# A change to a kernel

A Trainium2 kernel in Tile for eight cores. Each change is traced through the code before it is run; then its result is given, and at the end why.

## The reference

~~~python
import numpy as np
import jax
import jax.numpy as jnp
def _softmax(x, axis=-1):
    return jax.nn.softmax(x, axis=axis)
def _gelu(x):
    return jax.nn.gelu(x, approximate=True)
def _silu(x):
    return jax.nn.silu(x)
def _sigmoid(x):
    return jax.nn.sigmoid(x)
def _layernorm(x, axis=-1, eps=1e-05):
    m = jnp.mean(x, axis=axis, keepdims=True)
    v = jnp.var(x, axis=axis, keepdims=True)
    return (x - m) / jnp.sqrt(v + eps)
def _scatter_add(tgt, idx, src, axis=0):
    return tgt.at[idx].add(src)
def _segment_sum(src, seg, n):
    return jax.ops.segment_sum(src, seg, n)
kernel_name = 'mk_adaln_d1_jaxref_r4_f33fa8'
def setup_float32(seed: int=0):
    np.random.seed(seed)
    _w = jnp.asarray
    def _L0_attn_setup():
        import jax, jax.numpy as jnp
        import numpy as np
        B, T, C, H = (4, 1024, 512, 16)
        Dh = C // H
        def _feature_map(x):
            return jax.nn.elu(x) + 1.0
        key = jax.random.key(0)
        ks = jax.random.split(key, 7)
        s = 0.02
        return {'x': jax.random.normal(ks[0], (B, T, C), dtype=jnp.float32), 'cos': jax.random.uniform(ks[1], (T, Dh), dtype=jnp.float32), 'sin': jax.random.uniform(ks[2], (T, Dh), dtype=jnp.float32), 'Wq': jax.random.normal(ks[3], (C, C), dtype=jnp.float32) * s, 'Wk': jax.random.normal(ks[4], (C, C), dtype=jnp.float32) * s, 'Wv': jax.random.normal(ks[5], (C, C), dtype=jnp.float32) * s, 'Wo': jax.random.normal(ks[6], (C, C), dtype=jnp.float32) * s}
    _L0_attn_in = _L0_attn_setup()
    def _L0_ffn_setup():
        import jax, jax.numpy as jnp
        import numpy as np
        IN_F, OUT_F = (512, 512)
        N_EXPERTS, RANK, TOP_K = (8, 128, 2)
        key = jax.random.key(0)
        k_x, k_r, k_a, k_b = jax.random.split(key, 4)
        hidden_states = jax.random.normal(k_x, (4, 1024, IN_F), dtype=jnp.float32)
        router_w = jax.random.normal(k_r, (IN_F, N_EXPERTS), dtype=jnp.float32) * IN_F ** (-0.5)
        Wa = jax.random.normal(k_a, (N_EXPERTS, IN_F, RANK), dtype=jnp.float32) * IN_F ** (-0.5)
        Wb = jax.random.normal(k_b, (N_EXPERTS, RANK, OUT_F), dtype=jnp.float32) * RANK ** (-0.5)
        return {'hidden_states': hidden_states, 'router_w': router_w, 'Wa': Wa, 'Wb': Wb}
    _L0_ffn_in = _L0_ffn_setup()
    _L0_c = _w((lambda *s: np.random.randn(*s).astype(np.float32) * 0.05)(2, 512))
    _L0_wmod = _w((lambda *s: np.random.randn(*s).astype(np.float32) * 0.05)(512, 6 * 512) * 512 ** (-0.5))
    _d = {'L0_attn_x': _L0_attn_in['x'], 'L0_attn_cos': _L0_attn_in['cos'], 'L0_attn_sin': _L0_attn_in['sin'], 'L0_attn_Wq': _L0_attn_in['Wq'], 'L0_attn_Wk': _L0_attn_in['Wk'], 'L0_attn_Wv': _L0_attn_in['Wv'], 'L0_attn_Wo': _L0_attn_in['Wo'], 'L0_ffn_router_w': _L0_ffn_in['router_w'], 'L0_ffn_Wa': _L0_ffn_in['Wa'], 'L0_ffn_Wb': _L0_ffn_in['Wb'], 'L0_c': _L0_c, 'L0_wmod': _L0_wmod}
    _x0 = _d['L0_attn_x']
    _d['L0_attn_x'] = jax.random.normal(jax.random.fold_in(jax.random.key(0), 1), (2, 1024, 512), dtype=_x0.dtype)
    del _x0
    return _d
def reference_float32(L0_attn_x, L0_attn_cos, L0_attn_sin, L0_attn_Wq, L0_attn_Wk, L0_attn_Wv, L0_attn_Wo, L0_ffn_router_w, L0_ffn_Wa, L0_ffn_Wb, L0_c, L0_wmod):
    def _L0_attn_ref(x, cos, sin, Wq, Wk, Wv, Wo):
        import jax, jax.numpy as jnp
        import numpy as np
        B, T, C, H = (4, 1024, 512, 16)
        Dh = C // H
        def _feature_map(x):
            return jax.nn.elu(x) + 1.0
        b, t, c = x.shape
        h, dh = (H, c // H)
        def proj(W):
            y = jnp.einsum('btc,oc->bto', x, W)
            return y.reshape(b, t, h, dh).transpose(0, 2, 1, 3)
        q = _feature_map(proj(Wq))
        k = _feature_map(proj(Wk))
        v = proj(Wv)
        kv = jnp.einsum('bhtd,bhte->bhde', k, v)
        z = 1.0 / (jnp.einsum('bhtd,bhd->bht', q, k.sum(axis=2)) + 1e-06)
        out = jnp.einsum('bhtd,bhde,bht->bhte', q, kv, z)
        out = out.transpose(0, 2, 1, 3).reshape(b, t, c)
        return jnp.einsum('btc,oc->bto', out, Wo)
    def _L0_ffn_ref(hidden_states, router_w, Wa, Wb):
        import jax, jax.numpy as jnp
        import numpy as np
        IN_F, OUT_F = (512, 512)
        N_EXPERTS, RANK, TOP_K = (8, 128, 2)
        B, S, D = hidden_states.shape
        x = hidden_states.reshape(-1, D)
        norm = jnp.maximum(jnp.linalg.norm(x, axis=-1, keepdims=True), 1e-12)
        router_logits = x / norm @ router_w
        routing_weights = jax.nn.softmax(router_logits.astype(jnp.float32), axis=-1)
        rw, selected_experts = jax.lax.top_k(routing_weights, TOP_K)
        rw = rw / jnp.sum(rw, axis=-1, keepdims=True)
        rw = rw.astype(hidden_states.dtype)
        combine = jnp.sum(jax.nn.one_hot(selected_experts, N_EXPERTS, dtype=rw.dtype) * rw[..., None], axis=1)
        out = jnp.zeros((x.shape[0], OUT_F), dtype=hidden_states.dtype)
        for e in range(N_EXPERTS):
            out = out + combine[:, e, None] * (x @ Wa[e] @ Wb[e])
        return out.reshape(B, S, OUT_F)
    x = L0_attn_x
    mod = (_silu(L0_c) @ L0_wmod).reshape(L0_c.shape[0], 6, 1, -1)
    sa, ca, ga, sb, cb, gb = (mod[:, 0], mod[:, 1], mod[:, 2], mod[:, 3], mod[:, 4], mod[:, 5])
    ga = (2 * (ga >= 0) - 1) * jnp.maximum(jnp.abs(ga), 0.25)
    gb = (2 * (gb >= 0) - 1) * jnp.maximum(jnp.abs(gb), 0.25)
    h = _layernorm(x, axis=-1) * (1 + ca) + sa
    x = x + ga * _L0_attn_ref(h, L0_attn_cos, L0_attn_sin, L0_attn_Wq, L0_attn_Wk, L0_attn_Wv, L0_attn_Wo)
    h = _layernorm(x, axis=-1) * (1 + cb) + sb
    x = x + gb * _L0_ffn_ref(h, L0_ffn_router_w, L0_ffn_Wa, L0_ffn_Wb)
    return x
_drawn_inputs = setup_float32
def setup_float32(seed=0):
    import zlib
    import numpy as np
    out = dict(_drawn_inputs(seed))
    spreads = {}
    factors = {'L0_attn_Wq': 8.0, 'L0_attn_Wk': 8.0, 'L0_attn_Wv': 6.904, 'L0_attn_Wo': 7.57}
    for name, (base, spread) in spreads.items():
        noise = np.random.default_rng([zlib.crc32(name.encode()), seed]).standard_normal(out[name].shape)
        drawn = base * np.exp(spread * noise) if base else spread * noise
        out[name] = jnp.asarray(drawn.astype(out[name].dtype))
    for name, factor in factors.items():
        out[name] = (out[name] * factor).astype(out[name].dtype)
    return out
def setup_inputs():
    return {k: jnp.asarray(v).astype(jnp.bfloat16) for k, v in setup_float32(0).items()}
def reference(**inputs):
    out = reference_float32(**{k: v.astype(jnp.float32) for k, v in inputs.items()})
    return jax.tree.map(lambda v: v.astype(jnp.bfloat16), out)
~~~

## The kernel

This version passes the check below.

~~~python
import numpy as np
from concourse import mybir, bass
from concourse.libnrt import PhysicalAddress, get_dma_mask_from_physical, logical_to_physical_core_id
F32 = mybir.dt.float32
BF = mybir.dt.bfloat16
ALU = mybir.AluOpType
ACT = mybir.ActivationFunctionType
NE = 8
def input_shard_spec():
    return {
        "L0_attn_x": ("core_a", ("core_b", "hbm"), None),
        "L0_wmod": (None, ("core_a", "core_b", "hbm")),
        "L0_attn_Wq": (("core_b", "hbm"), None),
        "L0_attn_Wk": (("core_b", "hbm"), None),
        "L0_attn_Wv": (("core_b", "hbm"), None),
        "L0_attn_Wo": (None, ("core_b", "hbm")),
        "L0_ffn_Wb": (("core_b", "hbm"), None, None),
    }
def _phys(arm, rank):
    base = arm.logical - arm.logical % 8
    return logical_to_physical_core_id((base + rank) % 128, arm.node_id_4, trn_type="TRN2")
def _engines(src, dst, free, n):
    ok = get_dma_mask_from_physical(src, dst) & free
    es = [e for e in range(16) if ok >> e & 1][:n]
    return sum(1 << e for e in es)
def kernel(tc, ins, outs):
    nc = tc.nc
    out = outs[0].rearrange("b t f -> (b t) f")
    pid = nc.sync.partition_id()
    from contextlib import ExitStack
    PE, DVE, AC, POOL, SP = (nc.tensor, nc.vector, nc.scalar, nc.gpsimd, nc.sync)
    with ExitStack() as st:
        sb = st.enter_context(tc.sbuf_pool(name="sb", bufs=1))
        wk = st.enter_context(tc.sbuf_pool(name="wk", bufs=2))
        pp = st.enter_context(tc.psum_pool(name="pp", bufs=5))
        px = st.enter_context(tc.psum_pool(name="px", bufs=1))
        E = mybir.EngineType
        def ps(shape, dt=F32):
            return pp.tile(shape, dt, name="ps", tag="ps")
        c2 = sb.tile([2, 512], BF, name="c2")
        xt = [sb.tile([128, 512], BF, name=f"xt{t}") for t in range(2)]
        wm = sb.tile([128, 4, 384], BF, name="wm")
        Ws = {nm: sb.tile([128, 512], BF, name="Ws" + nm) for nm in "kvq"}
        Ws["o"] = sb.tile([128, 4, 128], BF, name="Wso")
        WTs = {nm: sb.tile([128, 512], BF, name="WTs" + nm) for nm in "kvqo"}
        WT = {nm: sb.tile([128, 4, 512], BF, name="WT" + nm) for nm in "kvqo"}
        rw = sb.tile([128, 4, 8], BF, name="rw")
        wbs = sb.tile([128, 2, 512], BF, name="wbs")
        wbgs = sb.tile([128, 2, 512], BF, name="wbgs")
        wa = [sb.tile([128, 4, 128], BF, name=f"wa{e}") for e in range(8)]
        wbg = sb.tile([128, 4, 2, 512], BF, name="wbg")
        mall = sb.tile([128, 24], F32, name="mall")
        kvall = sb.tile([128, 4, 132], BF, name="kvall")
        recv = [sb.tile([128, 8, 256], BF, name=f"recv{i}") for i in range(4)]
        x1 = [[px.tile([128, 512], F32, name="x1a")], [px.tile([128, 256], F32, name=f"x1b{h}") for h in range(2)]]
        st.enter_context(tc.manual_schedule(engines={E.PE, E.DVE, E.Activation, E.SP, E.Pool}))
        def load_w(nm):
            src = ins["L0_attn_W" + nm]
            return SP.dma_start(out=Ws[nm][:], in_=src.rearrange("(n p) f -> p n f", p=128) if nm == "o" else src[:, :])
        def after(inst, other):
            tc.add_manual_dep(inst.ins, other.ins.name, mybir.DependencyInfo(mybir.DependencyClass.Sync, mybir.DependencyReason.DATA), reason="dma order")
        load_w("k")
        SP.dma_start(out=c2[:], in_=ins["L0_c"][:, :])
        xsrc = ins["L0_attn_x"][0].rearrange("(n p) f -> n p f", p=128)
        SP.dma_start(out=xt[0][:], in_=xsrc[0])
        SP.dma_start(out=wm[:], in_=ins["L0_wmod"].rearrange("(n p) f -> p n f", p=128))
        SP.dma_start(out=xt[1][:], in_=xsrc[1])
        load_w("v")
        ident = sb.tile([128, 128], BF, name="ident")
        POOL.memset(ident[:], 0.0)
        POOL.affine_select(
            out=ident[:], in_=ident[:], compare_op=ALU.not_equal, fill=1.0, base=0,
            pattern=[[-1, 128]], channel_multiplier=1)
        warm = sb.tile([128, 1], F32, name="warm")
        DVE.memset(warm[:], 0.0)
        AC.activation(warm[:], warm[:], ACT.Exp)
        ones = sb.tile([128, 1], BF, name="ones")
        DVE.memset(ones[:], 1.0)
        mhalf = sb.tile([128, 2], F32, name="mhalf")
        DVE.memset(mhalf[:], -0.5)
        va = [sb.tile([128, 16, 33], BF, name=f"va{t}") for t in range(2)]
        for t in range(2):
            DVE.memset(va[t][:, :, 32:33], 1.0)
        hmask = sb.tile([128, 4], F32, name="hmask")
        DVE.memset(hmask[:], 0.0)
        for hb in range(4):
            DVE.memset(hmask[32 * hb:32 * hb + 32, hb:hb + 1], 1.0)
        bdn = [sb.tile([128, 2, 4, 32], BF, name=f"bdn{i}") for i in range(2)]
        bdd = sb.tile([128, 4, 4], BF, name="bdd")
        def warmup(n):
            for _ in range(n):
                PE.matmul(x1[0][0][:, 0:128], ident[:], ident[:], start=True, stop=True)
        def warmup2(n):
            if n:
                p = ps([128, 128])
                for _ in range(n):
                    PE.matmul(p[:], ident[:], ident[:], start=True, stop=True)
        cc = st.enter_context(tc.collective(
            replica_groups=[list(range(8))],
            shared_outs=[mall[:], kvall[:], recv[0][:], recv[1][:], recv[2][:], recv[3][:], wbg[:]] + [WT[nm][:] for nm in "kvqo"], sems=15))
        s_mod, s_kv, s_wb, *rest = cc.sems
        s_w = dict(zip("kvqo", rest[:4]))
        s_o = rest[4:]
        def share(arm, src, slot, sem):
            r = arm.logical % 8
            free = 0xFFFF
            transfers = []
            for q in range(4):
                dst = _phys(arm, r - r % 4 + q)
                pa = PhysicalAddress.from_phys(dst)
                m = _engines(arm.pa.phys, dst, free, 4)
                free &= ~m
                transfers.append(bass.RemoteDMATransfer(
                    dma_engine_mask=m, srcs=[src],
                    dsts=[bass.Dst(slot(r % 4), rid=arm.pa.rid, pnc=pa.pnc, write_sem=sem.sem)]))
            cc.remote_dma_fused(transfers)
        def wshare(arm, nm):
            share(arm, WTs[nm][:], lambda r: WT[nm][:, r, :], s_w[nm])
        def wtrans(nm, eng):
            pw = ps([128, 4, 128], BF)
            for n in range(4):
                src = Ws["o"][:, n, :] if nm == "o" else Ws[nm][:, n * 128:(n + 1) * 128]
                PE.transpose(pw[:, n, :], src, ident[:])
            dst = WTs[nm][:].rearrange("p (n f) -> p n f", n=4)
            if eng is DVE:
                DVE.tensor_copy(out=dst, in_=pw[:])
            else:
                return AC.copy(out=dst, in_=pw[:])
        def wrhs(nm, n):
            if nm == "o":
                return WT[nm][:, n, :]
            return WT[nm][:].rearrange("p r (n f) -> p r n f", n=4)[:, :, n, :]
        warmup(16)
        kev = wtrans("k", AC)
        after(load_w("q"), kev)
        pc = ps([128, 4, 2], BF)
        for n in range(4):
            PE.transpose(pc[:, n, :], c2[:, n * 128:(n + 1) * 128], ident[:2, :2])
        cT = sb.tile([128, 4, 2], F32, name="cT")
        DVE.tensor_copy(out=cT[:], in_=pc[:])
        th = sb.tile([128, 4, 2], F32, name="th")
        AC.activation(th[:], cT[:], ACT.Exp, scale=-1.0)
        warmup(15)
        mv = sb.tile([128, 2, 2], F32, name="mv")
        rs1 = [sb.tile([128, 1], F32, name=f"rs1{t}") for t in range(2)]
        def ln1_bn(t, h, aggr=True):
            if h == 0:
                b6l[t] = wk.tile([128, 2, 6], F32, name="b6")
            DVE.bn_stats(out=b6l[t][:, h, :], in_=xt[t][:, h * 256:(h + 1) * 256])
            if h == 1 and aggr:
                DVE.bn_aggr(out=mv[:, t, :], in_=b6l[t][:])
        b6l = [None, None]
        def ln1_rstd(t):
            POOL.tensor_scalar(out=rs1[t][:], in0=mv[:, t, 1:2], scalar1=1e-5, scalar2=None, op0=ALU.add)
            POOL.tensor_tensor(out=rs1[t][:], in0=rs1[t][:], in1=mhalf[:, 0:1], op=ALU.pow)
        ln1_bn(0, 0)
        ln1_bn(0, 1)
        DVE.tensor_scalar(out=th[:], in0=th[:], scalar1=1.0, scalar2=None, op0=ALU.add)
        DVE.reciprocal(out=th[:], in_=th[:])
        sT = sb.tile([128, 4, 2], BF, name="sT")
        DVE.tensor_tensor(out=sT[:], in0=th[:], in1=cT[:], op=ALU.mult)
        ln1_bn(1, 0)
        ln1_bn(1, 1, False)
        pm = ps([128, 3, 2])
        for i in range(3):
            for n in range(4):
                PE.matmul(pm[:, i, :], wm[:, n, i * 128:(i + 1) * 128], sT[:, n, :], start=n == 0, stop=n == 3)
        mods = sb.tile([128, 2, 4, 3], F32, name="mods")
        DVE.tensor_copy(
            out=mods[:], in_=pm[:].rearrange("p i b -> p b i").unsqueeze(2).to_broadcast([128, 2, 4, 3]))
        DVE.bn_aggr(out=mv[:, 1, :], in_=b6l[1][:])
        wtrans("v", AC)
        warmup(2)
        pt = [None, None]
        def ln1_norm(t):
            xn = wk.tile([128, 512], BF, name="xn")
            DVE.tensor_scalar(out=xn[:], in0=xt[t][:], scalar1=mv[:, t, 0:1], scalar2=rs1[t][:], op0=ALU.subtract, op1=ALU.mult)
            return xn
        def ln1_tr(t, xn):
            pt[t] = [ps([128, 2, 128], BF) for _ in range(2)]
            for n in range(4):
                PE.transpose(pt[t][n % 2][:, n // 2, :], xn[:, n * 128:(n + 1) * 128], ident[:])
        hT = [[sb.tile([128, 128], BF, name=f"hT{t}{n}") for n in range(4)] for t in range(2)]
        def hT_evac(t, ns=range(4)):
            for n in ns:
                src = pt[t][n % 2][:, n // 2, :]
                if n % 2 == 0:
                    DVE.tensor_scalar(out=hT[t][n][:], in0=src, scalar1=md[:, 4 + n:5 + n], scalar2=mall[:, n:n + 1], op0=ALU.mult, op1=ALU.add)
                else:
                    AC.activation(hT[t][n][:], src, ACT.Identity, scale=md[:, 4 + n:5 + n], bias=mall[:, n:n + 1])
        for arm in tc.SwitchCoreId([E.Pool]):
            wshare(arm, "k")
            ln1_rstd(0)
            inc = cc.remote_dma_broadcast_einops(
                mall[:], mods[:].rearrange("p b s i -> p (b s i)"), remote_sem=s_mod, rearrange="R p (S c) -> S p (R c)")
            ln1_rstd(1)
            wshare(arm, "v")
        xn0 = ln1_norm(0)
        ln1_tr(0, xn0)
        warmup(11)
        cc.wait_inc(s_mod, inc, acquire=[mall[:]])
        md = sb.tile([128, 24], F32, name="md")
        DVE.tensor_scalar(out=md[:, 4:8], in0=mall[:, 4:8], scalar1=1.0, scalar2=None, op0=ALU.add)
        hT_evac(0, (0, 1))
        hT_evac(0, (3,))
        qev = wtrans("q", AC)
        xn1 = ln1_norm(1)
        hT_evac(0, (2,))
        def elu1(dst, src, shape, nm):
            e = wk.tile(shape, BF, name="e" + nm)
            ex = AC.activation(e[:], src, ACT.Exp)
            DVE.tensor_scalar(out=e[:], in0=e[:], scalar1=1.0, scalar2=None, op0=ALU.min)
            DVE.scalar_tensor_tensor(out=dst, in0=src, scalar=1.0, in1=e[:], op0=ALU.add, op1=ALU.max)
            return ex
        kk = [sb.tile([128, 512], BF, name=f"kk{t}") for t in range(2)]
        def proj(nm, t):
            p = ps([128, 512])
            for n in range(4):
                PE.matmul(p[:], hT[t][n][:], wrhs(nm, n), start=n == 0, stop=n == 3)
            return p
        def kmul(t):
            for h in range(16):
                hb = h % 4
                PE.matmul(pkv[32 * hb:32 * hb + 32, h // 4, :], kk[t][:, h * 32:h * 32 + 32], va[t][:, h, :],
                          start=t == 0 and h < 4, stop=t == 1, tile_position=(0, 32 * hb), skip_group_check=True)
        def qproj(pq, m2, i, ts=range(2)):
            m = m2 * 2 + i
            for t in ts:
                for n in range(4):
                    PE.matmul(pq[:, i, t * 128:(t + 1) * 128], WT["q"][:, m, n * 128:(n + 1) * 128], hT[t][n][:], start=n == 0, stop=n == 3)
        def vcopy(t, pv):
            AC.copy(out=va[t][:, :, 0:32], in_=pv[:].rearrange("p (h e) -> p h e", e=32))
        cc.wait_inc(s_w["k"], 16, acquire=[WT["k"][:]])
        pk0 = ps([128, 512])
        for n in range(4):
            PE.matmul(pk0[:], hT[0][n][:], wrhs("k", n), start=n == 0, stop=n == 3)
            if n == 1:
                ln1_tr(1, xn1)
                hT_evac(1)
        for arm in tc.SwitchCoreId([E.Pool]):
            wshare(arm, "q")
        DVE.tensor_scalar(out=md[:, 16:20], in0=mall[:, 16:20], scalar1=1.0, scalar2=None, op0=ALU.add)
        g2 = mall[:].rearrange("p (a s) -> p a s", a=2)[:, :, 8:12]
        sg = sb.tile([128, 2, 4], F32, name="sg")
        ab = sb.tile([128, 2, 4], F32, name="ab")
        DVE.tensor_scalar(out=sg[:], in0=g2, scalar1=0.0, scalar2=2.0, op0=ALU.is_ge, op1=ALU.mult)
        DVE.tensor_scalar(out=sg[:], in0=sg[:], scalar1=-1.0, scalar2=None, op0=ALU.add)
        DVE.scalar_tensor_tensor(out=ab[:], in0=g2, scalar=-1.0, in1=g2, op0=ALU.mult, op1=ALU.max)
        DVE.scalar_tensor_tensor(out=md[:].rearrange("p (a s) -> p a s", a=2)[:, :, 8:12], in0=ab[:], scalar=0.25, in1=sg[:], op0=ALU.max, op1=ALU.mult)
        gbb = sb.tile([128, 4], BF, name="gbb")
        DVE.tensor_copy(out=gbb[:], in_=md[:, 20:24])
        kex = elu1(kk[0][:], pk0[:], [128, 512], "k")
        after(load_w("o"), kex)
        SP.dma_start(out=wbs[:], in_=ins["L0_ffn_Wb"].rearrange("e r o -> r e o"))
        SP.dma_start(out=rw[:], in_=ins["L0_ffn_router_w"].rearrange("(n p) e -> p n e", p=128))
        def load_wa(e):
            return SP.dma_start(out=wa[e][:], in_=ins["L0_ffn_Wa"][e].rearrange("(n p) r -> p n r", p=128))
        load_wa(0)
        pk1 = proj("k", 1)
        elu1(kk[1][:], pk1[:], [128, 512], "k")
        cc.wait_inc(s_w["v"], 16, acquire=[WT["v"][:]])
        pv0 = proj("v", 0)
        vcopy(0, pv0)
        for h in range(2):
            p = ps([128, 256])
            for n in range(4):
                PE.matmul(p[:], hT[1][n][:], WT["v"][:].rearrange("p r (n f) -> p r n f", n=4)[:, 2 * h:2 * h + 2, n, :], start=n == 0, stop=n == 3)
            dst, src = va[1][:, 8 * h:8 * h + 8, 0:32], p[:].rearrange("p (h e) -> p h e", e=32)
            if h == 0:
                AC.copy(out=dst, in_=src)
            else:
                DVE.tensor_copy(out=dst, in_=src)
        pkv = ps([128, 4, 33])
        kmul(0)
        cc.wait_inc(s_w["q"], 16, acquire=[WT["q"][:]])
        pq0 = ps([128, 2, 256])
        qproj(pq0, 0, 0, (0,))
        kmul(1)
        qproj(pq0, 0, 0, (1,))
        def wo_scale(m):
            DVE.tensor_scalar(out=Ws["o"][:, m, :], in0=Ws["o"][:, m, :], scalar1=md[:, 8 + m:9 + m], scalar2=None, op0=ALU.mult)
        wo_scale(0)
        wo_scale(1)
        kvs = sb.tile([128, 132], BF, name="kvs")
        kvev = DVE.tensor_copy(out=kvs[:], in_=pkv[:].rearrange("p j e -> p (j e)"))
        wo_scale(2)
        wo_scale(3)
        qproj(pq0, 0, 1)
        eq = [sb.tile([128, 2, 256], BF, name=f"eq{i}") for i in range(2)]
        rq = [sb.tile([128, 2, 256], BF, name=f"rq{i}") for i in range(2)]
        def qelu_a(i, pq):
            AC.activation(eq[i][:], pq[:], ACT.Exp)
            AC.activation(rq[i][:], pq[:], ACT.Relu)
        def qelu_b(i):
            DVE.tensor_scalar(out=eq[i][:], in0=eq[i][:], scalar1=1.0, scalar2=None, op0=ALU.min)
        for e in range(1, 3):
            after(load_wa(e), kvev)
        qelu_a(0, pq0)
        oev = wtrans("o", AC)
        for e in range(3, 8):
            after(load_wa(e), oev)
        qelu_b(0)
        pq1 = ps([128, 2, 256])
        qproj(pq1, 1, 0)
        qproj(pq1, 1, 1)
        qelu_a(1, pq1)
        pg = ps([128, 512])
        for n in range(4):
            PE.matmul(pg[:, n * 128:(n + 1) * 128], gbb[:, n:n + 1].to_broadcast([128, 128]), ident[:], start=True, stop=True)
        gbc = sb.tile([128, 512], BF, name="gbc")
        AC.copy(out=gbc[:], in_=pg[:])
        for arm in tc.SwitchCoreId([E.Pool]):
            share(arm, kvs[:], lambda r: kvall[:, r, :], s_kv)
            wshare(arm, "o")
            for e in range(2):
                POOL.tensor_tensor(out=wbgs[:, e, :], in0=wbs[:, e, :], in1=gbc[:], op=ALU.mult)
            share(arm, wbgs[:], lambda r: wbg[:, r], s_wb)
        cc.wait_inc(s_kv, 16, acquire=[kvall[:]])
        pks = ps([128, 4, 33])
        for r in range(4):
            PE.matmul(pks[:].rearrange("p j e -> p (j e)"), ident[:], kvall[:, r, :], start=r == 0, stop=r == 3)
        def residual(t):
            w = 512 // len(x1[t])
            for i, p in enumerate(x1[t]):
                PE.matmul(p[:], ident[:], xt[t][:, i * w:(i + 1) * w], start=True, stop=True)
        residual(0)
        def bdn_dve(i):
            DVE.tensor_tensor(out=bdn[i][:], in0=pks[:, 2 * i:2 * i + 2, 0:32].unsqueeze(2).to_broadcast([128, 2, 4, 32]),
                              in1=hmask[:].unsqueeze(1).unsqueeze(3).to_broadcast([128, 2, 4, 32]), op=ALU.mult)
        S = [dict(), dict()]
        pds = []
        def attn_den(h, add=True):
            pd = ps([128, 2, 8])
            for t in range(2):
                for j in range(2):
                    for k, q in enumerate((eq, rq)):
                        PE.matmul(pd[:, t, 4 * j:4 * j + 4], q[h][:, j, t * 128:(t + 1) * 128], bdd[:, 2 * h + j, :], start=k == 0, stop=k == 1)
            pds.append(pd)
            if add:
                attn_add(h)
        def attn_add(h):
            z = sb.tile([128, 2, 8], F32, name=f"rz{h}")
            DVE.tensor_scalar(out=z[:], in0=pds[h][:], scalar1=1e-6, scalar2=None, op0=ALU.add)
            rz.append(z)
        def attn_rz(h):
            DVE.reciprocal(out=rz[h][:], in_=rz[h][:])
        def attn_num(t, h):
            s = S[t]
            ts = slice(t * 128, (t + 1) * 128)
            p = ps([128, 2, 4, 32])
            for j in range(2):
                for k, q in enumerate((eq, rq)):
                    PE.matmul(p[:, j, :, :].rearrange("p a b -> p (a b)"), q[h][:, j, ts], bdn[h][:, j, :, :].rearrange("p a b -> p (a b)"), start=k == 0, stop=k == 1)
            s.setdefault("num", []).append(p)
        def attn_dve(t, h):
            s = S[t]
            a = wk.tile([128, 2, 128], BF, name=f"att{h}")
            DVE.tensor_tensor(out=a[:].rearrange("p j (a b) -> p j a b", b=32), in0=s["num"][h][:],
                              in1=rz[h][:, t, :].rearrange("p (j a) -> p j a", a=4).unsqueeze(3).to_broadcast([128, 2, 4, 32]), op=ALU.mult)
            s.setdefault("att", []).append(a)
        def attn_tr(t, h, eng):
            s = S[t]
            p = ps([128, 2, 128], BF)
            for i in range(2):
                PE.transpose(p[:, i, :], s["att"][h][:, i, :], ident[:])
            a = wk.tile([128, 2, 128], BF, name=f"attT{h}")
            if eng is AC:
                AC.copy(out=a[:], in_=p[:])
            else:
                DVE.tensor_copy(out=a[:], in_=p[:])
            s.setdefault("attT", []).append(a)
        def wo_pe(t, h):
            s = S[t]
            w = 512 // len(x1[t])
            for i, p in enumerate(x1[t]):
                for n in (2 * h, 2 * h + 1):
                    PE.matmul(p[:], s["attT"][h][:, n % 2, :], wrhs("o", n)[:, i * w:(i + 1) * w], start=False, stop=n == 3, skip_group_check=True)
        def ln2_bn(t, i):
            s = S[t]
            k = len(x1[t])
            if i == 0:
                s["b6"] = wk.tile([128, k, 6], F32, name=f"b6b{t}")
            DVE.bn_stats(out=s["b6"][:, i, :], in_=x1[t][i][:])
            if i == k - 1:
                s["mv"] = wk.tile([128, 2], F32, name="mvb")
                DVE.bn_aggr(out=s["mv"][:], in_=s["b6"][:])
        def ln2_stats(t):
            for i in range(len(x1[t])):
                ln2_bn(t, i)
        def ln2_center(t):
            s = S[t]
            s["xc"] = wk.tile([128, 512], BF, name="xc")
            w = 512 // len(x1[t])
            for i, p in enumerate(x1[t]):
                AC.activation(s["xc"][:, i * w:(i + 1) * w], p[:], ACT.Identity, scale=-1.0, bias=s["mv"][:, 0:1])
        def ln2_rstd(t):
            s = S[t]
            s["rs"] = wk.tile([128, 1], F32, name="rs2")
            POOL.tensor_scalar(out=s["rs"][:], in0=s["mv"][:, 1:2], scalar1=1e-5, scalar2=None, op0=ALU.add)
            POOL.tensor_tensor(out=s["rs"][:], in0=s["rs"][:], in1=mhalf[:, 0:1], op=ALU.pow)
        def ln2_diag(t, eng):
            s = S[t]
            s["dg"] = wk.tile([128, 128], BF, name="dg")
            eng.tensor_scalar(out=s["dg"][:], in0=ident[:], scalar1=s["rs"][:], scalar2=-1.0, op0=ALU.mult, op1=ALU.mult)
        def ln2_tr(t):
            s = S[t]
            s["pt2"] = [ps([128, 2, 128]) for _ in range(2)]
            for n in range(4):
                PE.matmul(s["pt2"][n // 2][:, n % 2, :], s["xc"][:, n * 128:(n + 1) * 128], s["dg"][:], start=True, stop=True)
        def h2_evac(t, i, engs=(DVE, AC)):
            s = S[t]
            if "h2" not in s:
                s["h2"] = [wk.tile([128, 2, 128], BF, name=f"h2{h}") for h in range(2)]
            if DVE in engs:
                DVE.tensor_scalar(out=s["h2"][0][:, i, :], in0=s["pt2"][0][:, i, :], scalar1=md[:, 16 + i:17 + i], scalar2=mall[:, 12 + i:13 + i], op0=ALU.mult, op1=ALU.add)
            if AC in engs:
                AC.activation(s["h2"][1][:, i, :], s["pt2"][1][:, i, :], ACT.Identity, scale=md[:, 18 + i:19 + i], bias=mall[:, 14 + i:15 + i])
        def router_pe(t):
            s = S[t]
            s["pr"] = ps([128, 136])
            for n in range(4):
                PE.matmul(s["pr"][:, 0:8], s["h2"][n // 2][:, n % 2, :], rw[:, n, :], start=n == 0, stop=n == 3)
            for n in range(4):
                PE.matmul(s["pr"][:, 8:136], s["h2"][n // 2][:, n % 2, :], s["h2"][n // 2][:, n % 2, :], start=n == 0, stop=n == 3)
        def ha_pe(t, g):
            s = S[t]
            p = ps([128, 4, 128])
            for i in range(4):
                e = g * 4 + i
                for n in range(4):
                    PE.matmul(p[:, i, :], wa[e][:, n, :], s["h2"][n // 2][:, n % 2, :], start=n == 0, stop=n == 3)
            s.setdefault("pha", []).append(p)
            s.setdefault("ha", [])
        def ha_evac(t, g):
            s = S[t]
            h = wk.tile([128, 4, 128], BF, name=f"ha{g}")
            AC.copy(out=h[:], in_=s["pha"][g][:])
            s["ha"].append(h)
        def router_a(t):
            s = S[t]
            s["ss"] = wk.tile([128, 1], F32, name="ss")
            dgm = wk.tile([128, 128], F32, name="dgm")
            DVE.scalar_tensor_tensor(out=dgm[:], in0=s["pr"][:, 8:136], scalar=1.0, in1=ident[:], op0=ALU.mult, op1=ALU.mult, accum_out=s["ss"][:])
            DVE.tensor_scalar(out=s["ss"][:], in0=s["ss"][:], scalar1=1e-24, scalar2=None, op0=ALU.max)
            s["rn"] = wk.tile([128, 1], F32, name="rn")
            POOL.tensor_tensor(out=s["rn"][:], in0=s["ss"][:], in1=mhalf[:, 0:1], op=ALU.pow)
            s["m8"] = wk.tile([128, 8], F32, name="m8")
            DVE.max(out=s["m8"][:], in_=s["pr"][:, 0:8])
            s["df"] = wk.tile([128, 8], F32, name="df")
            DVE.tensor_scalar(out=s["df"][:], in0=s["pr"][:, 0:8], scalar1=s["m8"][:, 0:1], scalar2=None, op0=ALU.subtract)
        def router_b(t):
            s = S[t]
            s["ex"] = wk.tile([128, 8], F32, name="ex")
            AC.activation(s["ex"][:], s["df"][:], ACT.Exp, scale=s["rn"][:])
        def router_c(t):
            s = S[t]
            wgt = wk.tile([128, 8], F32, name="wgt")
            sm = wk.tile([128, 1], F32, name="sm")
            DVE.scalar_tensor_tensor(out=wgt[:], in0=s["pr"][:, 0:8], scalar=s["m8"][:, 1:2], in1=s["ex"][:], op0=ALU.is_ge, op1=ALU.mult, accum_out=sm[:])
            rsm = wk.tile([128, 1], F32, name="rsm")
            DVE.reciprocal(out=rsm[:], in_=sm[:])
            s["comb"] = wk.tile([128, 8], BF, name="comb")
            DVE.tensor_scalar(out=s["comb"][:], in0=wgt[:], scalar1=rsm[:], scalar2=None, op0=ALU.mult)
        def comb_pe(t):
            s = S[t]
            s["pcb"] = []
            for g in range(2):
                p = ps([128, 4, 128])
                for i in range(4):
                    e = g * 4 + i
                    PE.matmul(p[:, i, :], s["comb"][:, e:e + 1].to_broadcast([128, 128]), ident[:], start=True, stop=True)
                s["pcb"].append(p)
        def gt_dve(t, g, k=1):
            s = S[t]
            gT = wk.tile([128, 4, 128], BF, name=f"gT{g}")
            for i in range(k):
                sl = slice(4 * i // k, 4 * (i + 1) // k)
                DVE.tensor_tensor(out=gT[:, sl, :], in0=s["pcb"][g][:, sl, :], in1=s["ha"][g][:, sl, :], op=ALU.mult)
            s.setdefault("gT", []).append(gT)
        def cb_evac(t, g):
            c = wk.tile([128, 4, 128], BF, name="cb")
            AC.copy(out=c[:], in_=S[t]["pcb"][g][:])
            S[t]["pcb"][g] = c
        def wb_pe(t, i, g, es=range(4)):
            s = S[t]
            w = 512 // len(x1[t])
            for e in [4 * g + x for x in es]:
                PE.matmul(x1[t][i][:], s["gT"][g][:, e % 4, :], wbg[:, e // 2, e % 2, i * w:(i + 1) * w], start=False, stop=e == 7, skip_group_check=True)
        pieces = [(t, slice(h * 256, h * 256 + 256)) for t in range(2) for h in range(2)]
        def o_evac(t, h, eng):
            dst = recv[2 * t + h][:, 0, :]
            src = x1[0][0][:, h * 256:(h + 1) * 256] if t == 0 else x1[1][h][:]
            if eng is AC:
                AC.copy(out=dst, in_=src)
            else:
                DVE.tensor_copy(out=dst, in_=src)
        def send(ps_):
            for arm in tc.SwitchCoreId([E.Pool]):
                r = arm.logical % 8
                for i in ps_:
                    near, far = s_o[2 * i:2 * i + 2]
                    if r == 0:
                        cc.wait_inc(near, 3 * 16, acquire=[recv[i][:, 1:4, :]])
                        cc.wait_inc(far, 4 * 8, acquire=[recv[i][:, 4:8, :]])
                    else:
                        dst = _phys(arm, 0)
                        m = _engines(arm.pa.phys, dst, 0xFFFF, 16)
                        cc.remote_dma(recv[i][:, r, :], recv[i][:, 0, :], remote_sem=near if r < 4 else far, pid=PhysicalAddress.from_phys(dst).pnc,
                                      routing_id=arm.pa.rid, dma_engine_mask=m)
            for sls in ((slice(0, 1),), (slice(1, 4), slice(4, 8))):
                for i in ps_:
                    t, cols = pieces[i]
                    on = out.rearrange("(r n p) f -> n p r f", n=2, p=128)[t]
                    for sl in sls:
                        SP.dma_start(out=on[:, sl, cols], in_=recv[i][:, sl, :], cond=pid == 0, cond_hint=True)
        cc.wait_inc(s_w["o"], 16, acquire=[WT["o"][:]])
        cc.wait_inc(s_wb, 16, acquire=[wbg[:]])
        rz = []
        DVE.tensor_tensor(out=bdd[:], in0=pks[:, :, 32:33].to_broadcast([128, 4, 4]),
                          in1=hmask[:].unsqueeze(1).to_broadcast([128, 4, 4]), op=ALU.mult)
        bdn_dve(0)
        attn_den(0, False)
        residual(1)
        qelu_b(1)
        attn_add(0)
        bdn_dve(1)
        attn_rz(0)
        attn_den(1)
        attn_num(0, 0)
        attn_num(1, 0)
        attn_dve(0, 0)
        attn_rz(1)
        attn_num(0, 1)
        attn_tr(0, 0, AC)
        attn_dve(1, 0)
        attn_num(1, 1)
        attn_dve(0, 1)
        attn_tr(1, 0, AC)
        attn_dve(1, 1)
        attn_tr(0, 1, DVE)
        wo_pe(0, 0)
        attn_tr(1, 1, AC)
        wo_pe(0, 1)
        ln2_stats(0)
        ln2_rstd(0)
        ln2_center(0)
        wo_pe(1, 0)
        wo_pe(1, 1)
        warmup2(4)
        ln2_bn(1, 0)
        ln2_bn(1, 1)
        ln2_rstd(1)
        ln2_center(1)
        ln2_diag(0, DVE)
        ln2_diag(1, POOL)
        ln2_tr(0)
        h2_evac(0, 0)
        h2_evac(0, 1)
        ln2_tr(1)
        router_pe(0)
        h2_evac(1, 0, (AC, DVE))
        h2_evac(1, 1, (AC,))
        ha_pe(0, 0)
        router_a(0)
        h2_evac(1, 1, (DVE,))
        router_b(0)
        ha_evac(0, 0)
        ha_pe(0, 1)
        router_c(0)
        ha_evac(0, 1)
        comb_pe(0)
        gt_dve(0, 0, 2)
        gt_dve(0, 1)
        router_pe(1)
        router_a(1)
        router_b(1)
        for g in range(2):
            wb_pe(0, 0, g)
        o_evac(0, 0, AC)
        o_evac(0, 1, AC)
        ha_pe(1, 0)
        ha_evac(1, 0)
        router_c(1)
        comb_pe(1)
        cb_evac(1, 1)
        gt_dve(1, 0)
        ha_pe(1, 1)
        S[1]["ha"].append(S[1]["pha"][1])
        send([0, 1])
        gt_dve(1, 1, 2)
        wb_pe(1, 0, 0)
        wb_pe(1, 1, 0, (0, 1))
        wb_pe(1, 0, 1)
        o_evac(1, 0, AC)
        wb_pe(1, 1, 0, (2, 3))
        wb_pe(1, 1, 1)
        o_evac(1, 1, AC)
        send([2, 3])
~~~

## The check

Each version is built for the chip and then run in the instruction-level simulator with its race detector on. The run must end, and the outputs must be finite and agree with the reference within bounds. A version can fail by a data race, a semaphore race, a deadlock, NaN or inf, wrong values, a read of memory that it has not written, or a refusal by the build. The simulator fills memory that was never written with NaN and refuses most reads of bytes that still belong to an earlier tile. Tile gives a tile its slot at its first write; tiles of one tag take their slots in the order in which the code first writes them, while other ready work may be reordered; a deadlock over slots is found when the kernel is built.

## Change 1, to the kernel above

~~~diff
--- before.py
+++ after.py
@@ -52,7 +52,8 @@
         mall = sb.tile([128, 24], F32, name="mall")
         kvall = sb.tile([128, 4, 132], BF, name="kvall")
         recv = [sb.tile([128, 8, 256], BF, name=f"recv{i}") for i in range(4)]
-        x1 = [[px.tile([128, 512], F32, name="x1a")], [px.tile([128, 256], F32, name=f"x1b{h}") for h in range(2)]]
+        x1a = px.tile([128, 512], F32, name="x1a")
+        x1 = [[x1a[:, 0:256], x1a[:, 256:512]], [px.tile([128, 256], F32, name=f"x1b{h}") for h in range(2)]]
         st.enter_context(tc.manual_schedule(engines={E.PE, E.DVE, E.Activation, E.SP, E.Pool}))
         def load_w(nm):
             src = ins["L0_attn_W" + nm]
@@ -89,7 +90,7 @@
         bdd = sb.tile([128, 4, 4], BF, name="bdd")
         def warmup(n):
             for _ in range(n):
-                PE.matmul(x1[0][0][:, 0:128], ident[:], ident[:], start=True, stop=True)
+                PE.matmul(x1a[:, 0:128], ident[:], ident[:], start=True, stop=True)
         def warmup2(n):
             if n:
                 p = ps([128, 128])
@@ -396,7 +397,7 @@
         def ln2_rstd(t):
             s = S[t]
             s["rs"] = wk.tile([128, 1], F32, name="rs2")
-            POOL.tensor_scalar(out=s["rs"][:], in0=s["mv"][:, 1:2], scalar1=1e-5, scalar2=None, op0=ALU.add)
+            (DVE if t == 0 else POOL).tensor_scalar(out=s["rs"][:], in0=s["mv"][:, 1:2], scalar1=1e-5, scalar2=None, op0=ALU.add)
             POOL.tensor_tensor(out=s["rs"][:], in0=s["rs"][:], in1=mhalf[:, 0:1], op=ALU.pow)
         def ln2_diag(t, eng):
             s = S[t]
@@ -404,24 +405,24 @@
             eng.tensor_scalar(out=s["dg"][:], in0=ident[:], scalar1=s["rs"][:], scalar2=-1.0, op0=ALU.mult, op1=ALU.mult)
         def ln2_tr(t):
             s = S[t]
-            s["pt2"] = [ps([128, 2, 128]) for _ in range(2)]
-            for n in range(4):
-                PE.matmul(s["pt2"][n // 2][:, n % 2, :], s["xc"][:, n * 128:(n + 1) * 128], s["dg"][:], start=True, stop=True)
+            s["pt2"] = [ps([128, 128]) for _ in range(4)] if t == 0 else [p[:, i, :] for p in [ps([128, 2, 128]) for _ in range(2)] for i in range(2)]
+            for n in (0, 2, 1, 3):
+                PE.matmul(s["pt2"][n][:], s["xc"][:, n * 128:(n + 1) * 128], s["dg"][:], start=True, stop=True)
         def h2_evac(t, i, engs=(DVE, AC)):
             s = S[t]
             if "h2" not in s:
                 s["h2"] = [wk.tile([128, 2, 128], BF, name=f"h2{h}") for h in range(2)]
             if DVE in engs:
-                DVE.tensor_scalar(out=s["h2"][0][:, i, :], in0=s["pt2"][0][:, i, :], scalar1=md[:, 16 + i:17 + i], scalar2=mall[:, 12 + i:13 + i], op0=ALU.mult, op1=ALU.add)
+                DVE.tensor_scalar(out=s["h2"][0][:, i, :], in0=s["pt2"][i][:], scalar1=md[:, 16 + i:17 + i], scalar2=mall[:, 12 + i:13 + i], op0=ALU.mult, op1=ALU.add)
             if AC in engs:
-                AC.activation(s["h2"][1][:, i, :], s["pt2"][1][:, i, :], ACT.Identity, scale=md[:, 18 + i:19 + i], bias=mall[:, 14 + i:15 + i])
+                AC.activation(s["h2"][1][:, i, :], s["pt2"][2 + i][:], ACT.Identity, scale=md[:, 18 + i:19 + i], bias=mall[:, 14 + i:15 + i])
         def router_pe(t):
             s = S[t]
             s["pr"] = ps([128, 136])
+            for n in (0, 2, 1, 3):
+                PE.matmul(s["pr"][:, 8:136], s["h2"][n // 2][:, n % 2, :], s["h2"][n // 2][:, n % 2, :], start=n == 0, stop=n == 3)
             for n in range(4):
                 PE.matmul(s["pr"][:, 0:8], s["h2"][n // 2][:, n % 2, :], rw[:, n, :], start=n == 0, stop=n == 3)
-            for n in range(4):
-                PE.matmul(s["pr"][:, 8:136], s["h2"][n // 2][:, n % 2, :], s["h2"][n // 2][:, n % 2, :], start=n == 0, stop=n == 3)
         def ha_pe(t, g):
             s = S[t]
             p = ps([128, 4, 128])
@@ -489,7 +490,7 @@
         pieces = [(t, slice(h * 256, h * 256 + 256)) for t in range(2) for h in range(2)]
         def o_evac(t, h, eng):
             dst = recv[2 * t + h][:, 0, :]
-            src = x1[0][0][:, h * 256:(h + 1) * 256] if t == 0 else x1[1][h][:]
+            src = x1[t][h][:]
             if eng is AC:
                 AC.copy(out=dst, in_=src)
             else:
@@ -541,7 +542,8 @@
         wo_pe(0, 0)
         attn_tr(1, 1, AC)
         wo_pe(0, 1)
-        ln2_stats(0)
+        ln2_bn(0, 0)
+        ln2_bn(0, 1)
         ln2_rstd(0)
         ln2_center(0)
         wo_pe(1, 0)
@@ -568,15 +570,17 @@
         ha_pe(0, 1)
         router_c(0)
         ha_evac(0, 1)
+        router_pe(1)
         comb_pe(0)
         gt_dve(0, 0, 2)
         gt_dve(0, 1)
-        router_pe(1)
         router_a(1)
         router_b(1)
-        for g in range(2):
-            wb_pe(0, 0, g)
+        wb_pe(0, 0, 0)
+        wb_pe(0, 1, 0)
+        wb_pe(0, 0, 1)
         o_evac(0, 0, AC)
+        wb_pe(0, 1, 1)
         o_evac(0, 1, AC)
         ha_pe(1, 0)
         ha_evac(1, 0)
~~~

### Trace

1. The diff, hunk by hunk.
 - `x1a = px.tile([128, 512]...)`: tile 0's accumulator stays one PSUM bank (512 fp32 = 2 KiB), but `x1[0]` becomes two column views, 0:256 and 256:512. `x1[1]` is unchanged: two tiles.
 - `warmup` writes `x1a[:, 0:128]`, the same bytes as before.
 - `ln2_rstd`: for t=0 the add of 1e-5 moves from POOL to DVE.
 - `ln2_tr`: t=0 takes four `ps` tiles, t=1 takes two with four views; the order is n = 0, 2, 1, 3.
 - `h2_evac`: reads `pt2[i]` and `pt2[2 + i]`.
 - `router_pe`: the 8:136 group comes before the 0:8 group.
 - `o_evac`: source is `x1[t][h][:]`.
 - `ln2_stats(0)` becomes `ln2_bn(0, 0)` and `ln2_bn(0, 1)`.
 - `router_pe(1)` moves ahead of `comb_pe(0)`; `wb_pe` for t=0 is split into halves, with `o_evac(0, 0, AC)` between them.

2. Views and shapes. `len(x1[0])` is now 2, so every `w = 512 // len(x1[t])` gives 256 for t=0. `residual`, `wo_pe`, `ln2_center` and `wb_pe` slice the right operand as `i * w:(i + 1) * w`, which is 0:256 and 256:512. These match the views in width and column. `ln2_bn` makes `b6` as [128, 2, 6], fills i=0 and i=1, and aggregates at `i == k - 1`, so both calls are needed and both are present. `o_evac(0, h)` reads the same columns as before. Shapes close.

3. Slots of tag `ps`. Is there a cycle, with five slots and four tiles in `ln2_tr(0)`? `px` holds three banks and `pp` five, eight in all. Before `ln2_tr(0)`, `warmup2(4)` writes W, which has no reader. Call the four tiles A0, A2, A1, A3 in write order; with W they fill five slots once the attention tiles are evacuated.
 - `ln2_tr(1)`: B0 takes W's slot, B1 takes A0's after the DVE half of `h2_evac(0, 0)`.
 - `router_pe(0)`: pr0 takes a slot of A2, freed by the ACT half of `h2_evac(0, 0)`.
 - `ha_pe(0, 0)` and `ha_pe(0, 1)` take the slots of A1 and A3, freed by `h2_evac(0, 1)`.
 - `router_pe(1)`, now earlier: pr1 needs B0's slot, freed by DVE's `h2_evac(1, 1, (DVE,))`, which stands before it and waits only on `ln2_tr(1)` and earlier DVE work.
 - `comb_pe(0)`: one tile takes B1's slot, the other pr0's, whose last reader is in `router_c(0)`, written earlier.
 - `ha_pe(1, 0)`: pha0's slot, freed by `ha_evac(0, 0)`. `comb_pe(1)`: slots of pha1 and of the first comb tile, freed by `ha_evac(0, 1)` and `gt_dve(0, 0, 2)`. `ha_pe(1, 1)`: another freed by `gt_dve(0, 1)` or `router_c(1)`.
 Every releasing instruction stands before the write that needs it, on a queue that does not wait for that write. No deadlock.

4. `ln2_tr` indices. For t=1 the comprehension `for p in [...] for i in range(2)` gives p0[0], p0[1], p1[0], p1[1], so index n is old `[n // 2][:, n % 2]`. `h2_evac` reads n = i on DVE and n = 2 + i on ACT, the same data as before. Each matmul is `start=True, stop=True`, so in t=1's shared banks the second start clears only bits, and nothing accumulates afterwards. Correct.

5. `router_pe` order. The sum of squares runs n = 0, 2, 1, 3 with start at n=0 (first) and stop at n=3 (last). The logits then run with a new start in the same bank. The 8:136 group is complete by then, and the Trainium skill's PSUM page says that a first matmul clears bits and not data. Values hold.

6. `ln2_rstd(0)`: DVE takes an SBUF input `mv` and writes `rs`; POOL then reads it. POOL touches no PSUM. Legal, and Tile orders the two engines.

7. `o_evac(0, 0, AC)` reads bank x1a while `wb_pe(0, 1, 1)` writes the other half. Can PE and ACT meet in that bank? Both are accesses to the one tile `x1a`, and Tile serializes two engines on one bank of a tensor. The read of columns 0:256 follows `wb_pe(0, 0, 1)`, which ends with e=7. No collision.

8. Accumulation in x1a. `residual(0)` is now two matmuls: `PE.matmul(p[:], ident[:], xt[t][:, i * w:(i + 1) * w], start=True, stop=True)` for i=0 and i=1. Does the second start harm the first half? By the PSUM page of the Trainium skill, a starting matmul clears the written bits of the whole 2 KiB bank over the quadrants written, whichever bytes it writes, and a later matmul without start overwrites where the bit is clear.
 - i=0: all 512 columns' bits cleared, then bits 0:256 set; data x[:, 0:256] written.
 - i=1: all 512 columns' bits cleared again, then bits 256:512 set; data x[:, 256:512] written. Columns 0:256 keep x but have clear bits.
 For t=1 the same loop is harmless, because `x1b0` and `x1b1` are separate tiles and PSUM tiles are padded to a bank.

9. Does anything set the bits of columns 0:256 again before they matter? After `residual(0)`, `warmup2` writes a `ps` tile and no `warmup` call remains. The next PE write to x1a is `wo_pe(0, 0)` with `start=False, skip_group_check=True`.
 - i=0, n=0: columns 0:256 have clear bits, so the product overwrites x and the bits are set.
 - i=0, n=1, and later n=2, n=3 in `wo_pe(0, 1)`: added.
 - i=1, n=0..3: bits are set, so everything is added to x.
 Columns 0:256 therefore hold only the gated attention output, and columns 256:512 hold x plus it.

10. Is clearing over the whole bank what the simulator does? `kmul` rests on the same rule: only `t == 0 and h < 4` start, one per quadrant on j=0, and the columns of j = 1..3 rely on that clear to overwrite a reused slot's contents. The passing kernel needs it, and the simulator is said to follow the written bits. `skip_group_check=True` on `wo_pe` and `wb_pe` leaves no group check there, and each residual matmul opens and closes its own group.

11. Size of the error. x is drawn with unit variance. For the first 128 rows of each core, x is lost from half the columns; `bn_stats` then sees a wrong mean and variance, so the router and the experts are fed wrong rows, and `o_evac(0, 0)` sends columns without the residual. All values stay finite: the variance has 1e-5 added, and the attention output is written data.

12. Weighing. Slots, shapes, operands and bank sharing close in steps 2 to 7. The one fault is in steps 8 and 9: the second `start=True` in bank x1a makes `wo_pe(0, 0)` overwrite the residual in columns 0:256. PE writes land in issue order, so this happens on every schedule, with no error on the way. The forecast is finite but wrong values.

Verdict before the run: it gives wrong values (chance of passing: 4 in 100).

### Result

The version gave wrong values.

~~~text
AssertionError: relative error 5.077162e-01 > 2e-2
assert 0.5077162056313252 < 0.02
~~~

## Trying a fix

Steps 8 and 9 found it: the relative error 5.077162e-01 against 2e-2 fits x lost from columns 0:256 of `x1a`. A repair can write both halves of the residual after one clear; a single matmul needs no unstarted write and no skipped check.

~~~diff
--- before.py
+++ after.py
@@ -322,6 +322,7 @@
             PE.matmul(pks[:].rearrange("p j e -> p (j e)"), ident[:], kvall[:, r, :], start=r == 0, stop=r == 3)
         def residual(t):
-            w = 512 // len(x1[t])
-            for i, p in enumerate(x1[t]):
+            dsts = x1[t] if t else [x1a]
+            w = 512 // len(dsts)
+            for i, p in enumerate(dsts):
                 PE.matmul(p[:], ident[:], xt[t][:, i * w:(i + 1) * w], start=True, stop=True)
         residual(0)
~~~

For t=0 the list holds only `x1a`, so `w` is 512 and one starting matmul writes x and sets the bits of all 512 columns. Every later write there has `start=False` and adds. For t=1 the two banks keep their own starts. No tile or slot is added, and 512 fp32 fit one bank. The remaining risk is a second value fault or a race around the half-bank evacuation, hidden by the large error; the trace closes both. Chance of passing: 95 in 100.

The patched version passed the check.

The run confirms that one starting matmul over `x1a` removes the fault; nothing was run on a chip. The patch cures it: x now lies in the bank with the bits of every column set. It gives up only the per-half residual matmuls of tile 0; the views, the split `wb_pe` and the early `o_evac` stay. The second half's matmul could instead drop its start, with `skip_group_check=True`; no run tried that.

## Why change 1 failed

The deciding rule is the Trainium skill's PSUM page: a first matmul clears the written bits, not the data, over the whole bank in the quadrants it writes. Before the change `x1[0]` had one element, so one start covered the bank. A chip would be harmed too: the page measured this clearing on trn2, with no error raised.

The trace in hindsight. The forecast before the first run was right. Steps 8 and 9 decided it, by following the bits through `residual(0)` to the next write to those columns. Step 10's use of `kmul` holds: four starts, one per quadrant, all on j=0.

One detail of step 2 is false: it says that `ln2_center` slices the right operand, but there the slice is on the output, `s["xc"][:, i * w:(i + 1) * w]`. The widths and columns match all the same, so the step's conclusion stands.

The failing run fits step 10's reading that the simulator clears the whole bank, and the patched version, in which tile 0 has a single start, bears it out. Neither run settles the slot walk of step 3 beyond this: the build found no slot deadlock. Step 3 took each tile to get a particular tile's old slot, which the printed code does not fix. No second fault showed once the patched version passed.

To carry over. When one PSUM accumulator is split into column views of the same bank, check every loop that now issues a `start=True` per view: a later start clears the earlier view's written bits, and a following `start=False` matmul overwrites its data.
